# A change to a kernel

A Trainium2 kernel in raw Bass. Each change is traced through the code before it is run; then its result is given, and at the end why.

## The inputs

From the reference program:

~~~python
kernel_name = 'mk_xattn_ffn_d2_seqx_r4_5405a5'
~~~

The reference program's inputs, by name, type and shape:

~~~text
x: float32 [16, 100, 512]
ctx_512: float32 [16, 361, 128]
L0_xattn_Wq: float32 [2048, 512]
L0_xattn_w_kc_q: float32 [16, 128, 384]
L0_xattn_w_kc_kv: float32 [16, 128, 128]
L0_xattn_W_qr: float32 [16, 384, 64]
L0_xattn_W_kr: float32 [16, 128, 64]
L0_xattn_Wo: float32 [512, 2048]
L0_ffn_w_gate_up: float32 [4096, 512]
L0_ffn_w_proj: float32 [512, 2048]
L1_xattn_Wq: float32 [512, 512]
L1_xattn_Wkv_expand: float32 [1024, 128]
L1_xattn_Wout: float32 [512, 512]
L1_ffn_gate_weight: float32 [32, 512]
L1_ffn_gate_up_proj: float32 [32, 384, 512]
L1_ffn_down_proj: float32 [32, 512, 192]
L1_ffn_layer_alpha: float32 []
~~~

## The kernel

This version passes the check below. Parts that the changes do not touch are left out, as marked.

~~~python
from contextlib import ExitStack
import numpy as np
import concourse.bass as bass
from concourse import mybir
ALU = mybir.AluOpType
ACT = mybir.ActivationFunctionType
AX = mybir.AxisListType.X
F32 = mybir.dt.float32
F16 = mybir.dt.float16
BF16 = mybir.dt.bfloat16
P = 128
BATCH, SEQ, DIM = 16, 100, 512
# ... lines 13 to 17 left out
KEYS, DC = 361, 128
# ... lines 19 to 25 left out
NEXP, INTER, TOPK, TAU = 32, 192, 8, 0.05
# ... lines 27 to 31 left out
    def __init__(self, core, name, per=1, depth=0):
# ... lines 33 to 35 left out
    def after(self, n, part=None):
# ... lines 37 to 40 left out
    def __init__(self, core, name, slots, per, depth=0):
# ... lines 42 to 98 left out
    def __init__(self, core, ctx, tag, group, banks=2):
        self.core, self.group, self.tag = core, group, tag
# ... lines 101 to 192 left out
def prepare(core, w):
    nc = core.nc
    core.gate = (w["gateT"], w["alpha"])
# ... lines 196 to 210 left out
    with ExitStack() as ctx:
# ... lines 212 to 217 left out
        parts = core.sb(ctx, "kv_parts_sb", [P, 2, 4, 3, DC], F16)
# ... lines 219 to 236 left out
        with nc.Block() as block:
            @block.sync
            def _(sp):
# ... lines 240 to 243 left out
                def save_context(b, p):
                    sp.wait_ge(lo.sem, lo.after(b))
                    sp.dma_start(core.kv_parts[b], parts[:, p].rearrange("p q j d -> p (q j d)")
# ... lines 247 to 303 left out
            def _(pe):
# ... lines 305 to 330 left out
                for ring in (lat_turned, turned):
                    ring.start(pe)
# ... lines 333 to 342 left out
            def _(act):
                def context_hi(i, b, p):
                    act.wait_ge(saved[p].sem, saved[p].room(i))
                    act.wait_ge(roped.sem, roped.after(b))
                    nc.scalar.activation(parts[:, p, 0], r[:, p], ACT.Copy).then_inc(hi.sem, 1)
                    act.wait_ge(turned.sem, turned.after(b))
                    nc.scalar.activation(lat_parts[:, p, 0, :], lat_cols(p), ACT.Copy).then_inc(hi.sem, 1)
                    nc.scalar.activation(parts[:, p, 2], key_cols(p), ACT.Copy).then_inc(hi.sem, 1)
# ... lines 351 to 376 left out
            def _(dve):
                def context_lo(b, p):
                    dve.wait_ge(hi.sem, hi.after(b, 1))
                    nc.vector.tensor_tensor(parts[:, p, 1], r[:, p], parts[:, p, 0], ALU.subtract
# ... lines 381 to 384 left out
                    nc.vector.tensor_tensor(parts[:, p, 3], key_cols(p), parts[:, p, 2], ALU.subtract
# ... lines 386 to 430 left out
        self.nc, self.core, D = core.nc, core, self.D
# ... lines 432 to 482 left out
def attention0(core, w_ternary, ln_next):
# ... lines 484 to 503 left out
    with ExitStack() as ctx:
# ... lines 505 to 533 left out
        with nc.Block() as block:
# ... lines 535 to 560 left out
            def _(pe):
                def queries(c, hp):
# ... lines 563 to 572 left out
                    for j, (w, a, k) in enumerate(terms):
# ... lines 574 to 576 left out
                def against_keys(c, hp):
# ... lines 578 to 586 left out
                    for j, (w, part) in enumerate(terms):
# ... lines 588 to 592 left out
                def scores(c, s, e):
# ... lines 594 to 602 left out
                    for hh in range(2 * e, 2 * e + 2):
                        for j, (a, k) in enumerate(((0, 2), (1, 2), (0, 3))):
# ... lines 605 to 623 left out
                def values(c, s):
# ... lines 625 to 631 left out
                    for j, (u, k, a) in enumerate(terms):
# ... lines 633 to 640 left out
                def output(c, i, first=0, last=HALF):
# ... lines 642 to 648 left out
                    spread_at = {n * HALF // len(units): u for n, u in enumerate(units)}
# ... lines 650 to 728 left out
            def _(act):
# ... lines 730 to 770 left out
                for c in range(NCH):
# ... lines 772 to 808 left out
                    else:
                        for m, units in enumerate(((3, 4, 5), (6, 7, 8), (9, 10, 11), ())):
# ... lines 811 to 929 left out
        self.core, self.nc, D = core, core.nc, self.D
# ... lines 931 to 1020 left out
    core.split_gu = nc.dram_tensor("split_gu", [PAIRS, P, KT, 2 * 2 * 2 * INTER], F16, kind="Internal").ap()
    core.split_d = nc.dram_tensor("split_d", [PAIRS, P, 2, 3 * DIM], F16, kind="Internal").ap()
# ... lines 1023 to 1254 left out
class Banks:
    def __init__(self, core, ctx, name, n, order):
        self.ps = core.banks(ctx, name, n)
        self.free = [core.sem(f"{name}{k}_free") for k in range(n)]
        self.place = {use: divmod(k, n) for k, use in enumerate(order)}
# ... lines 1260 to 1310 left out
def attention1(core, ln_all):
# ... lines 1312 to 1314 left out
    core.mask = core.hT_lo[0:SEQ, 0, 0:BATCH * NEXP].rearrange("p (b e) -> p b e", e=NEXP)
# ... lines 1316 to 1331 left out
    core.xtab = nc.dram_tensor("xtab", [ROWS, XCOLS], F32, kind="Internal").ap()
    core.acc = [nc.dram_tensor(f"acc{k}", [ROWS, DIM], F32, kind="Internal").ap() for k in range(2)]
# ... lines 1334 to 1340 left out
    with ExitStack() as ctx:
# ... lines 1342 to 1385 left out
        with nc.Block() as block:
# ... lines 1387 to 1419 left out
            def _(pe):
# ... lines 1421 to 1424 left out
                def sum_up(out, terms):
                    for n, (w, a) in enumerate(terms):
# ... lines 1427 to 1445 left out
                def scores(b):
# ... lines 1447 to 1458 left out
                    for m in range(KT):
                        for i, (a, k) in enumerate(((0, 0), (1, 0), (0, 1))):
# ... lines 1461 to 1474 left out
                def values(b):
# ... lines 1476 to 1479 left out
                    for m in range(KT):
                        for i, (w, a) in enumerate(((0, 0), (0, 1), (1, 0))):
# ... lines 1482 to 1673 left out
            def _(dve):
# ... lines 1675 to 1677 left out
                for n, (out, a, b, scale) in enumerate(((wq, 0, KT, W1_Q), (wkv, 2 * KT, 2 * KT + 2, W1_KV),
# ... lines 1679 to 1879 left out
NB = 4
GU_COLS = KT * 2 * INTER
RING = 2 * GU_COLS + 5 * DIM
# ... lines 1883 to 1887 left out
NX, NACC, NO = 8, 2, 3
class ExpertWeights:
    def __init__(self, core, ctx):
        self.core, self.nc = core, core.nc
        self.ring = core.sb(ctx, "ring", [P, NB * RING], F16)
        self.w_in = Slots(core, "expert_in", NB, per=96)
    def load(self, sp, e):
        core, q, x, r = self.core, e // 2, e % 2, e % NB * RING
        d, h = r + 2 * GU_COLS, P // 2
        sem = self.w_in[e % NB].sem
        main, tail = core.split_d[q][:, :, x * DIM:(x + 1) * DIM], core.split_d[q][x * h:(x + 1) * h, :, 2 * DIM:3 * DIM]
        def pair(rows, col, n):
            return self.ring[rows, d + col * DIM:d + (col + n) * DIM]
        sp.dma_start(self.ring[:, r:d].rearrange("p (k n) -> p k n", k=KT),
                     core.split_gu[q].rearrange("p k (e n) -> p k e n", e=2)[:, :, x, :]).then_inc(sem, 16)
        sp.dma_start(pair(slice(0, P), 0, 2).rearrange("p (h n) -> p h n", h=2), main).then_inc(sem, 16)
        sp.dma_start(pair(slice(0, h), 2, 2).rearrange("p (h n) -> p h n", h=2), tail).then_inc(sem, 16)
        sp.dma_start(pair(slice(h, P), 2, 1), main[0:h, 0, :]).then_inc(sem, 16)
        sp.dma_start(pair(slice(0, h), 4, 1), main[h:P, 0, :]).then_inc(sem, 16)
        sp.dma_start(pair(slice(h, P), 4, 1), tail[:, 0, :]).then_inc(sem, 16)
def route(core, t, ew, ln):
# ... lines 1909 to 1915 left out
    consts = core.sem("route_consts")
    mask = core.mask
    core.slots = core.sb(core.whole, "slot_rows", [P, TABLE], mybir.dt.int32)
    core.sources = core.sb(core.whole, "slot_sources", [P, TABLE], mybir.dt.int32)
    core.xg = core.sb(core.whole, "xg", [P, NX, XCOLS], F32)
    core.tile_tab = core.sb(core.whole, "tile_tab", [1, TABLE // GROUP, 3, GROUP], mybir.dt.int32)
    core.end_tab = core.sb(core.whole, "end_tab", [1, NEXP], mybir.dt.int32)
    core.ident_h = core.sb(core.whole, "ident_h", [P, P], F16)
    with ExitStack() as ctx:
# ... lines 1925 to 1939 left out
        after = core.sb(ctx, "tile_after", [NEXP, TILES], BF16)
# ... lines 1941 to 1946 left out
        listf = core.sb(ctx, "slots_f", [P, 2, TILES], F32)
        rank_ps = core.banks(ctx, "rank_ps", 1)[0]
        cnt_ps = core.banks(ctx, "count_ps", 1)[0]
        list_ps = core.banks(ctx, "list_ps", 1)[0]
        rank = rank_ps[0:SEQ, :].rearrange("p (b e) -> p b e", e=NEXP)
        countT = cnt_ps[0:NEXP, 0:P]
        base_end = cnt_ps[:, P:P + 2 * NEXP]
        end_col = cnt_ps[0:NEXP, 3 * P:3 * P + 1]
        expert_row = cnt_ps[0:1, 2 * P - 64:2 * P - 64 + TILES]
        slot_list = list_ps[:, 0:TILES]
        assert 2 * NEXP <= P - 64 and 2 * P - 64 + TILES <= 3 * P
        def one_hot(out, n, of):
            return nc.vector.tensor_tensor(out, iota8[:, 0:n, :], of.unsqueeze(1).to_broadcast([SEQ, n, TOPK]),
                                           ALU.is_equal)
        with nc.Block() as block:
            @block.sync
            def _(sp):
                for e in range(NB):
                    ew.load(sp, e)
            @block.tensor
            def _(pe):
                pe.wait_ge(consts, 1)
                for b in range(BATCH):
                    last = nc.tensor.matmul(countT, mask[:, b, :], ones[0:SEQ, :], start=(b == 0), stop=(b == BATCH - 1))
                last.then_inc(counted, 1)
                nc.tensor.matmul(rank, core.unseen[:, 0, :], mask[:, :, :], start=True, stop=False,
                                 skip_group_check=True)
                for b in range(BATCH - 1):
                    later = BATCH - 1 - b
                    last = nc.tensor.matmul(rank[:, b + 1:BATCH, :], ones[0:SEQ, 0:SEQ],
                                            mask[:, b:b + 1, :].to_broadcast([SEQ, later, NEXP]),
                                            start=False, stop=(b == BATCH - 2), skip_group_check=True)
                last.then_inc(counted, 1)
                pe.wait_ge(chain, TILES_STEP)
                pe.wait_ge(consts, TRI_MADE)
                nc.tensor.matmul(base_end, cnt_b[:, :], tri[:, :, :].rearrange("p h e -> p (h e)"), start=True, stop=True)
                nc.tensor.matmul(end_col, tri[:, 1, :], cnt_b[:, 0:1], start=True, stop=True).then_inc(based, 1)
                pe.wait_ge(chain, AFTER_STEP)
                nc.tensor.matmul(expert_row, ones[0:NEXP, 0:1], after[:, :], start=True, stop=True).then_inc(placed, 1)
                for b in range(BATCH):
                    pe.wait_ge(rank_hot.sem, rank_hot.after(b))
                    pe.wait_ge(tile_id.sem, tile_id.after(b))
                    for k in range(TOPK):
                        n = b * TOPK + k
                        last = nc.tensor.matmul(slot_list, hot_j[:, b % OH, :, k], hot_id[:, b % OH, k, :],
                                                start=(n == 0), stop=(n == NU - 1))
                    last.then_inc(hot_used.sem, 1)
            @block.scalar
            def _(act):
                nc.scalar.activation(core.ident_h[:, :], core.ident[:, :], ACT.Copy)
                act.wait_ge(consts, ROUTE_CONSTS)
                for b in range(BATCH):
                    act.wait_ge(tile_hot.sem, tile_hot.after(b))
                    if b >= OH:
                        act.wait_ge(hot_used.sem, hot_used.after(b - OH))
                    nc.scalar.activation(hot_id[:, b % OH], hot_q[:, b % OH].rearrange("p n k -> p k n"), ACT.Copy,
                                         scale=token[:, b:b + 1]).then_inc(tile_id.sem, 1)
            @block.gpsimd
            def _(pool):
                n = [0]
                def const(ins):
                    n[0] += 1
                    ins.then_inc(consts, 1)
                const(nc.gpsimd.memset(ones[:, :], 1.0))
                const(nc.gpsimd.tensor_copy(tri[:, 0, :], core.unseen[0:NEXP, 0, 0:NEXP]))
                pool.wait_ge(consts, n[0])
                const(nc.gpsimd.tensor_tensor(tri[:, 1, :], tri[:, 0, :], core.ident_b[0:NEXP, 0:NEXP], ALU.add))
                assert n[0] == TRI_MADE
                const(nc.gpsimd.iota(spread[:, 0, :, :], [[1, 2], [1, NEXP]], base=0, channel_multiplier=0,
                                     allow_small_or_imprecise_dtypes=True))
                const(nc.gpsimd.iota(endT[:, 0:1], [[0, 1]], base=1, channel_multiplier=1,
                                     allow_small_or_imprecise_dtypes=True))
                const(nc.gpsimd.iota(tile_of[:, :], [[1, TILES]], base=0, channel_multiplier=0,
                                     allow_small_or_imprecise_dtypes=True))
                pool.wait_ge(consts, n[0])
                const(nc.gpsimd.tensor_copy(iota8[:, :, :], tile_of[0:SEQ, :].unsqueeze(2).to_broadcast([SEQ, TILES, TOPK])))
                const(nc.gpsimd.memset(tiles[:, :, :], 0.0))
                const(nc.gpsimd.iota(token[:, :], [[SEQ, BATCH]], base=1, channel_multiplier=1,
                                     allow_small_or_imprecise_dtypes=True))
                const(nc.gpsimd.iota(spare[:, :], [[0, 1]], base=TOK + 1, channel_multiplier=1,
# ... lines 2027 to 2033 stand in the diff
                def done(ins):
                    n[0] += 1
                    ins.then_inc(chain, 1)
                    dve.wait_ge(chain, n[0])
                def tt(out, a, b, op):
                    done(nc.vector.tensor_tensor(out, a, b, op))
                def ts(out, a, x, y, op0, op1=None):
                    if op1 is None:
                        done(nc.vector.tensor_scalar(out, a, x, None, op0))
                    else:
                        done(nc.vector.tensor_scalar(out, a, x, y, op0, op1))
                dve.wait_ge(counted, 1)
                ts(cnt[:, 0, :], countT, (P - 1) / 2.0, 1.0 / P, ALU.add, ALU.mult)
                ts(cnt[:, 1, :], cnt[:, 0, :], ROUND, None, ALU.add)
                ts(cnt_b[:, :], cnt[:, 1, :], ROUND, 1.0, ALU.subtract, ALU.max)
                assert n[0] == TILES_STEP
                dve.wait_ge(based, 1)
                dve.wait_ge(consts, ROUTE_CONSTS)
                ts(room[:, :], base_end[:, 2 * NEXP - 1:2 * NEXP], -1.0 / NEXP, TILES / NEXP, ALU.mult, ALU.add)
                ts(endT[:, 1:2], endT[:, 0:1], room[0:NEXP, 0:1], ROUND, ALU.mult, ALU.add)
                done(nc.vector.scalar_tensor_tensor(endT[:, 2:3], endT[:, 1:2], ROUND, end_col, ALU.subtract, ALU.add))
                ts(spread[:, 1, :, :], spread[:, 0, :, :], room[:, 0:1], ROUND, ALU.mult, ALU.add)
                done(nc.vector.scalar_tensor_tensor(spread[:, 1, :, :], spread[:, 1, :, :], ROUND,
                                                    base_end.rearrange("p (h e) -> p h e", h=2), ALU.subtract, ALU.add))
                ts(shift[:, :], spread[0:SEQ, 1, 0, :], -float(P), FAR, ALU.mult, ALU.add)
                ts(core.end_tab[:, :], spread[0:1, 1, 1, :], 1.0, None, ALU.add)
                ts(after[:, :], tile_of[0:NEXP, :], endT[:, 2:3], None, ALU.is_ge)
                assert n[0] == AFTER_STEP
                dve.wait_ge(counted, 2)
                tt(sel[:, :, :], shift[:, :].unsqueeze(1).to_broadcast([SEQ, BATCH, NEXP]), rank, ALU.subtract)
                tt(sel[:, :, :], sel[:, :, :], mask[:, :, :], ALU.mult)
                for b in range(BATCH):
                    nc.vector.max(z8[:, b, :], sel[:, b, :]).then_inc(z_top, 1)
                dve.wait_ge(z_top, BATCH)
                ts(pos, z8, -1.0, FAR, ALU.mult, ALU.add)
                ts(q, pos, -(P - 1) / 2.0, 1.0 / P, ALU.add, ALU.mult)
                ts(q, q, ROUND, None, ALU.add)
                ts(q, q, ROUND, None, ALU.subtract)
                ts(q16[:, :, :], q, 0.0, None, ALU.add)
                done(nc.vector.scalar_tensor_tensor(j8, q, -float(P), pos, ALU.mult, ALU.add))
                ts(j16[:, :, :], j8, 0.0, None, ALU.add)
                assert n[0] == PLACE_STEP
                for b in range(BATCH):
                    if b >= OH:
                        dve.wait_ge(tile_id.sem, tile_id.after(b - OH))
                    one_hot(hot_q[:, b % OH], TILES, q16[:, b, :]).then_inc(tile_hot.sem, 1)
                    if b >= OH:
                        dve.wait_ge(hot_used.sem, hot_used.after(b - OH))
                    one_hot(hot_j[:, b % OH], P, j16[:, b, :]).then_inc(rank_hot.sem, 1)
                    if b == 1:
                        dve.wait_ge(placed, 1)
                        e, f, g = (tiles[:, k, 0:TILES] for k in range(3))
                        ts(e, expert_row, NEXP - 1.0, None, ALU.min)
                        ts(f, e, -(NB - 1) / 2.0, 1.0 / NB, ALU.add, ALU.mult)
                        ts(f, f, ROUND, None, ALU.add)
                        ts(f, f, ROUND, None, ALU.subtract)
                        done(nc.vector.scalar_tensor_tensor(g, f, -float(NB), e, ALU.mult, ALU.add))
                        def table(k):
                            return core.tile_tab[:, :, k, :]
                        def grouped(k):
                            return tiles[:, k, :].rearrange("p (a g) -> p a g", g=GROUP)
                        ts(table(0), grouped(2), float(RING), None, ALU.mult)
                        ts(table(1), grouped(0), 1.0, None, ALU.add)
                        ts(table(2), grouped(0), float(DIM), None, ALU.add)
                dve.wait_ge(hot_used.sem, hot_used.after(BATCH - 1))
                ts(listf[:, 1, :], slot_list, 0.0, 2.0 * ROWS, ALU.is_equal, ALU.mult)
                tt(listf[:, 1, :], listf[:, 1, :], slot_list, ALU.add)
                ts(core.sources[:, 0:TILES], listf[:, 1, :], -1.0, None, ALU.add)
                ts(listf[:, 0, :], slot_list, 0.0, spare[:, 0:1], ALU.is_equal, ALU.mult)
                tt(listf[:, 0, :], listf[:, 0, :], slot_list, ALU.add)
                ts(core.slots[:, 0:TILES], listf[:, 0, :], -1.0, None, ALU.add)
ROUTE_CONSTS = 10
TRI_MADE = 3
TILES_STEP = 3
AFTER_STEP = TILES_STEP + 8
PLACE_STEP = AFTER_STEP + 9
def experts(core, t, ew, out):
    nc = core.nc
    x_in = Slots(core, "slots_in", NX, per=16)
    x_turned, x_copied = Steps(core, "x2_turned"), Steps(core, "x2_copied")
# ... lines 2114 to 2122 left out
    with ExitStack() as ctx:
# ... lines 2124 to 2142 left out
        with nc.Block() as block:
            @block.sync
            def _(sp):
                down.start(sp)
                for e in range(NEXP):
                    sp.wait_ge(ew.w_in[e % NB].sem, ew.w_in[e % NB].after(e // NB))
                    sp.sem_inc(w_ready, 1)
                    if e >= 2 and e - 2 + NB < NEXP:
                        end = sp.value_load(core.end_tab[0:1, e - 2:e - 1], min_val=1, max_val=TILES + 1)
                        sp.wait_ge(down.sem, end)
                        ew.load(sp, e - 2 + NB)
# ... lines 2154 to 2157 left out
                    for a in range(NACC):
                        sp.dma_start(total[a][:, piece(k)], flat(core.acc[a][0:TOK, :])[:, piece(k)]
                                     ).then_inc(back[k].sem, 16)
                for k in range(PARTS):
                    sp.wait_ge(summed, k + 1)
                    sp.dma_start(flat(out.rearrange("b s d -> (b s) d"))[:, piece(k)], total[0][:, piece(k)]
                                 ).then_inc(stored, 16)
                sp.wait_ge(stored, 16 * PARTS)
            @block.gpsimd
            def _(pool):
                def gather(i):
                    if i >= NX:
                        pool.wait_ge(x_turned.sem, x_turned.after(i - NX))
                    nc.gpsimd.indirect_dma_start(
                        out=xg[:, i % NX, :], out_offset=None, in_=core.xtab[:, :],
                        in_offset=bass.IndirectOffsetOnAxis(ap=core.sources[:, i:i + 1], axis=0),
                        bounds_check=ROWS - 1, oob_is_err=False).then_inc(x_in[i % NX].sem, 16)
                def scatter(i):
                    pool.wait_ge(weighed.sem, weighed.after(i))
                    if i >= NACC:
                        o = i - NACC
                        pool.wait_ge(put[o % NO].sem, put[o % NO].after(o // NO))
                    nc.gpsimd.indirect_dma_start(
                        out=core.acc[i % NACC][:, :],
                        out_offset=bass.IndirectOffsetOnAxis(ap=core.slots[:, i:i + 1], axis=0),
                        in_=rows[:, i % NO, :], in_offset=None, bounds_check=ROWS - 1, oob_is_err=True,
                        compute_op=ALU.add).then_inc(put[i % NO].sem, 16)
                for i in range(NX):
                    gather(i)
                for i in range(TILES):
                    scatter(i)
                    if i + NX < TILES:
                        gather(i + NX)
            @block.tensor
            def _(pe):
                place = {}
                def turn_x(i):
                    pe.wait_ge(x_in[i % NX].sem, x_in[i % NX].after(i // NX))
                    if i >= 2:
                        pe.wait_ge(x_copied.sem, x_copied.after(i - 2))
                    parts = xg[:, i % NX, 0:DIM].bitcast(F16)
                    for k in range(2 * KT):
                        last = nc.tensor.transpose(half(x_ps[i % 2], 2 * KT)[:, k, :], parts[:, k * P:(k + 1) * P],
                                                   core.ident_h[:, :])
                    last.then_inc(x_turned.sem, 1)
                def ring(i, col, n, parts=P):
                    return ew.ring[0:parts, bass.ds(place[i][0] + col, n)]
                TERMS = [(k, w, a) for k in range(KT) for w, a in ((0, 0), (0, 1), (1, 0))]
                def load_place(i):
                    _, regs = nc.values_load_multi_w_load_instructions(
                        core.tile_tab[0:1, i // GROUP, 0:2, :].rearrange("p k g -> p (k g)"),
                        engines=[mybir.EngineType.PE], min_val=0, max_val=(NB - 1) * RING,
                        skip_runtime_bounds_check_because="made from an expert's number modulo the ring's slots")
                    for g in range(GROUP):
                        place[i + g] = [regs[g], regs[GROUP + g]]
                def check_place(i):
                    place[i][1] = nc.s_assert_within(place[i][1], 1, NEXP)
                def up(i, terms):
                    if terms[0] == TERMS[0]:
                        pe.wait_ge(x_copied.sem, x_copied.after(i))
                        if i >= 2:
                            pe.wait_ge(made.sem, made.after(i - 2))
                        pe.wait_ge(w_ready, place[i][1])
                    for k, w, a in terms:
                        last = nc.tensor.matmul(g_ps[i % 2][:, 0:2 * INTER], xT[:, i % 2, a * KT + k, :],
                                                ring(i, (2 * k + w) * 2 * INTER, 2 * INTER),
                                                start=((k, w, a) == TERMS[0]), stop=((k, w, a) == TERMS[-1]))
                    if terms[-1] == TERMS[-1]:
                        last.then_inc(gu.sem, 1)
                def turn_h(i):
                    pe.wait_ge(h_lo.sem, h_lo.after(i))
                    if i >= 2:
                        pe.wait_ge(h_copied.sem, h_copied.after(i - 2))
                    out_ = half(h_ps[i % 2], 3)
                    both = hc[:, i % 2].rearrange("p h n -> p (h n)")
                    for pair in range(3):
                        last = nc.tensor.transpose(out_[:, pair, :], both[:, pair * P:(pair + 1) * P], core.ident_h[:, :])
                    last.then_inc(h_turned.sem, 1)
                def downs(i):
                    pe.wait_ge(h_copied.sem, h_copied.after(i))
# ... lines 2238 to 2244 stand in the diff
                load_place(0)
                check_place(0)
                turn_x(0)
                for i in range(TILES + 2):
                    if i >= 2:
                        downs(i - 2)
                    if i + 1 < TILES:
                        turn_x(i + 1)
                    if i < TILES:
                        up(i, TERMS[0:6])
                    if 1 <= i < TILES + 1:
                        turn_h(i - 1)
                    if i < TILES:
                        up(i, TERMS[6:9])
                    if i + 1 < TILES:
                        if (i + 1) % GROUP == 0:
                            load_place(i + 1)
                        check_place(i + 1)
                    if i < TILES:
                        up(i, TERMS[9:12])
            @block.scalar
            def _(act):
                col = {}
                def silu(i):
                    act.wait_ge(gu.sem, gu.after(i))
                    if i >= 2:
                        act.wait_ge(made.sem, made.after(i - 2))
                    nc.scalar.activation(sg[:, i % 2, :], g_ps[i % 2][:, 0:INTER], ACT.Silu, scale=1.0 / W2
                                         ).then_inc(gated.sem, 1)
                def high(i):
                    act.wait_ge(made.sem, made.after(i))
                    if i >= 2:
                        act.wait_ge(h_turned.sem, h_turned.after(i - 2))
                    nc.scalar.activation(hc[:, i % 2, 0, :], hf[:, i % 2, :], ACT.Copy).then_inc(h_hi.sem, 1)
                def copy_h(i):
                    act.wait_ge(h_turned.sem, h_turned.after(i))
                    if i >= 2:
                        act.wait_ge(down.sem, down.after(i - 2))
                    nc.scalar.activation(hT[:, i % 2], half(h_ps[i % 2], 3), ACT.Copy).then_inc(h_copied.sem, 1)
                def weigh(i):
                    if i % GROUP == 0:
                        _, regs = nc.values_load_multi_w_load_instructions(
                            core.tile_tab[0:1, i // GROUP, 2, :], engines=[mybir.EngineType.Activation],
                            min_val=0, max_val=DIM + NEXP - 1,
                            skip_runtime_bounds_check_because="made from an expert's number, at most NEXP - 1")
                        for g in range(GROUP):
                            col[i + g] = regs[g]
                    act.wait_ge(down.sem, down.after(i))
                    if i >= NO:
                        act.wait_ge(put[i % NO].sem, put[i % NO].after(i // NO - 1))
                    scale = xg[:, i % NX, bass.ds(col[i], 1)]
                    nc.scalar.activation(rows[:, i % NO, :], d_ps[i % 2][:, :], ACT.Copy, scale=scale
                                         ).then_inc(weighed.sem, 1)
                for i in range(TILES + 2):
                    if i >= 2:
                        weigh(i - 2)
                    if 1 <= i < TILES + 1:
                        copy_h(i - 1)
                    if i < TILES:
                        silu(i)
                        high(i)
            @block.vector
            def _(dve):
                def copy_x(i):
                    dve.wait_ge(x_turned.sem, x_turned.after(i))
                    if i >= 2:
                        dve.wait_ge(gu.sem, gu.after(i - 2))
                    nc.vector.tensor_copy(xT[:, i % 2], half(x_ps[i % 2], 2 * KT)).then_inc(x_copied.sem, 1)
                def product(i):
                    dve.wait_ge(gated.sem, gated.after(i))
                    if i >= 2:
                        dve.wait_ge(h_lo.sem, h_lo.after(i - 2))
                    nc.vector.scalar_tensor_tensor(hf[:, i % 2, :], sg[:, i % 2, :], 1.0 / W2,
                                                   g_ps[i % 2][:, INTER:2 * INTER], ALU.mult, ALU.mult
                                                   ).then_inc(made.sem, 1)
                def low(i):
                    dve.wait_ge(h_hi.sem, h_hi.after(i))
                    nc.vector.tensor_tensor(hc[:, i % 2, 1, :], hf[:, i % 2, :], hc[:, i % 2, 0, :], ALU.subtract
                                            ).then_inc(h_lo.sem, 1)
                copy_x(0)
# ... lines 2325 to 2341 left out
def build(nc, t, out):
    with ExitStack() as whole:
        core = Core(nc, whole)
        core.kv_parts = nc.dram_tensor("kv_parts", [BATCH, P, 4 * 3 * DC], F16, kind="Internal").ap()
        core.lat_parts = nc.dram_tensor("lat_parts", [P, 2, TOK], F16, kind="Internal").ap()
        core.ternary = nc.dram_tensor("ternary", [P, UNITS, DIM], BF16, kind="Internal").ap()
        core.combine = nc.dram_tensor("combine", [NEXP, TOK], F32, kind="Internal").ap()
        core.x_rows = core.sb(whole, "x_rows", [SEQ, BATCH, DIM], F32)
        core.hT_hi = core.sb(whole, "hT_hi", [P, KT, TOK], F16)
        core.hT_lo = core.sb(whole, "hT_lo", [P, KT, TOK], F16)
        core.ident = core.sb(whole, "ident", [P, P], F32)
        core.ident_b = core.sb(whole, "ident_b", [P, P], BF16)
        core.gsum = core.sb(whole, "gsum", [P, P], BF16)
        core.unseen = core.sb(whole, "unseen", [SEQ, 4, SEQ], BF16)
        core.causal = core.sb(whole, "causal", [SEQ, 4, SEQ], BF16)
        core.ones = core.sb(whole, "ones", [P, 1], F32)
        core.made = core.sem("const_made")
        core.descend = core.sb(whole, "descend", [SEQ, NEXP], F32)
# ... lines 2360 to 2379 left out
        core.accT = core.sb(whole, "accT", [P, KT, TOK], F32)
        ew = ExpertWeights(core, whole)
        route(core, t, ew, ln3)
        experts(core, t, ew, out)
# ... lines 2384 to 2421 left out
~~~

## The check

Each version is built for the chip and then run in the instruction-level simulator with its race detector on. The run must end, and the outputs must be finite and agree with the reference within bounds. A version can fail by a data race, a semaphore race, a deadlock, NaN or inf, wrong values, a read of memory that it has not written, or a refusal by the build. The simulator fills memory that was never written with NaN and refuses most reads of bytes that still belong to an earlier tile. The race detector takes semaphore waits and drains, with what follows from them, as order. Queue order serves between TensorE's matmuls and transposes, except in the row-tile case below; on another engine it does not order a compute instruction's write after an earlier compute instruction's read, whatever the distance. It also counts as data races, when nothing orders them, two engines on one PSUM bank and 32-partition quadrant, reads included; two matmuls from different row tiles of one tiling mode into one bank and quadrant; and two Pool instructions in which different Q7 cores both read or both write the same 16 partitions, the cores being counted from each operand's start partition. A wait on an engine's compute instruction covers its earlier compute instructions. Most reads of SBUF or PSUM bytes last written under another tensor's name are refused, padding included.

## Change 1, to the kernel above

~~~diff
--- before.py
+++ after.py
@@ -2027,7 +2027,9 @@
                                      allow_small_or_imprecise_dtypes=True))
                 assert n[0] == ROUTE_CONSTS
                 nc.gpsimd.memset(core.xg[:, :, :], 0.0).then_inc(consts, 1)
-                pool.wait_ge(consts, ROUTE_CONSTS + 1)
+                below = ew.ring[P // 2:P, :].rearrange("p (n c) -> p n c", n=NB)
+                nc.gpsimd.memset(below[:, :, 2 * GU_COLS + 3 * DIM:2 * GU_COLS + 4 * DIM], 0.0).then_inc(consts, 1)
+                pool.wait_ge(consts, ROUTE_CONSTS + 2)
             @block.vector
             def _(dve):
                 n = [0]
@@ -2238,7 +2240,7 @@
                     if i >= 2:
                         pe.wait_ge(weighed.sem, weighed.after(i - 2))
                     D = 2 * GU_COLS
-                    for n, (pair, col, parts) in enumerate(((0, 0, P), (0, 1, P), (1, 2, P), (1, 3, P // 2), (2, 4, P))):
+                    for n, (pair, col, parts) in enumerate(((0, 0, P), (0, 1, P), (1, 2, P), (1, 3, P), (2, 4, P))):
                         last = nc.tensor.matmul(d_ps[i % 2][:, :], hT[0:parts, i % 2, pair, :],
                                                 ring(i, D + col * DIM, DIM, parts), start=(n == 0), stop=(n == 4))
                     last.then_inc(down.sem, 1)
~~~

### Trace

1. The diff, hunk by hunk.
- Hunk 1, Pool block of `route`: adds the view `below` over partitions 64..127 of `ew.ring`, a memset of columns `2 * GU_COLS + 3 * DIM` to `2 * GU_COLS + 4 * DIM` in each of the `NB` slots, one more increment of `consts`, and a final wait of `ROUTE_CONSTS + 2`.
- Hunk 2, `downs` in `experts`: the fourth matmul (pair 1, col 3) contracts over `P` partitions instead of `P // 2`. It touches `hT[0:128, i % 2, 1, :]`, `ring` and `d_ps[i % 2]`.

2. Shapes. `KT` is left out; `hT_hi` is `[P, KT, TOK]` with `DIM` 512, which gives `KT` = 4. Then `GU_COLS` = 1536 and `RING` = 3072 + 2560 = 5632. `below` is [64, 4, 5632] in fp16. The memset covers columns 4608..5119 of each slot: ring columns 4608..5119 for slot 0, 15872..16383 for slot 2, 21504..22015 for slot 3, inside 22528. The operand is SBUF, which Pool can write, and the rearrange splits only the free dimension. No space is added.

3. Does a DMA of `ew.load` write the same bytes? With `d = r + 3072` and `h = 64`, the six destinations per slot are:
- `ring[:, r:d]`, all partitions, before col 0;
- `pair(slice(0, P), 0, 2)`, cols 0 and 1;
- `pair(slice(0, h), 2, 2)`, cols 2 and 3, partitions 0..63 only;
- `pair(slice(h, P), 2, 1)`, col 2, partitions 64..127;
- `pair(slice(0, h), 4, 1)` and `pair(slice(h, P), 4, 1)`, col 4.

Col 3 on partitions 64..127 is written by none. The first four loads run with no wait against Pool, but on disjoint bytes. The reloads for experts 4..31 use the same pattern, so the zeros last.

4. Counts on `consts`. Ten `const` calls give 10, the `xg` memset 11, the new memset 12. The assert stands before both and holds. PE waits for 1 and 3. At 1 only the `ones` memset has been counted, and Pool's own wait for 2 is unchanged. ACT and DVE wait for `ROUTE_CONSTS` = 10. Can the new increment help meet 10? After Pool's wait for 6, increments 7..10 are issued with no wait, followed by 11 and now 12. The Trainium skill, GPSIMD Engine Reference, says each Q7 core starts the next instruction when its own share is done, and an instruction completes when all eight cores have signalled, idle ones included. Each core takes the instructions in turn, so the twelfth cannot complete before the tenth. The final wait asks for the total of 12, which only all twelve increments meet.

5. Neighbours on Pool. The preceding instruction is the memset of `core.xg[:, :, :]`, partitions 0..127, with no wait before the new memset. The two tensors share no bytes. The check also counts two Pool instructions in which different Q7 cores both write the same 16 partitions, with cores counted from each operand's start partition. Does that apply?
- `xg` starts at partition 0: core 0 writes 0..15, core 4 writes 64..79, core 7 writes 112..127.
- `below` starts at partition 64: core 0 writes 64..79, core 1 writes 80..95, core 3 writes 112..127.

Partitions 64..79 are thus written by core 4 in the first memset and by core 0 in the second; likewise core 5 against 1, 6 against 2, 7 against 3.

6. Is there order between them? The last Pool wait before the pair is `pool.wait_ge(consts, n[0])` at 6, ahead of the `iota8` copy. The next is `pool.wait_ge(consts, ROUTE_CONSTS + 2)`, after both. The same skill page warns that consecutive Pool instructions are no barrier between the Q7 cores. Every other printed Pool output slice starts at partition 0, so this is the first shifted operand in the block. The writes to `iota8`, `token` and `spare` are also unordered with it. The rule names partitions, not bytes, so the pair counts as a data race on every schedule.

7. The matmul of hunk 2. Both operands now have 128 partitions from 0, as in the other four terms. `copy_h` writes all of `hT[:, i % 2]`, and `downs` waits on `h_copied.after(i)`. The upper half of pair 1 holds columns 192..255 of `both`, the start of the low part, finite values. Times the zeros they add nothing, so the sum in `d_ps` is unchanged for tile 0, a middle tile and the last. The bytes read were written under the name `ring`. Pool waits for 12 before the `route` block ends; the barrier at the block's end is not printed.

8. Weighing. Addresses, counts and values close in steps 2, 3, 4 and 7. The one open fault is steps 5 and 6, met in `route` before any expert matmul runs. The doubt is whether the detector needs shared bytes as well; the rule as stated does not. The forecast is a data race between the `xg` memset and the new memset on Pool.

Verdict before the run: it fails with a data race (chance of passing: 22 in 100).

### Result

The version failed with a data race.

~~~text
RaceCondition: Serialization hazard (Pool instruction with Q7 core 4 writing SBUF partitions 64-79 then Pool instruction with Q7 core 0 writing SBUF partitions 64-79): the earlier instruction is Pool instruction #219 and engine Pool is only synchronized with Pool instructions through #214 when the current instruction issues; two Q7 cores both reading, or both writing, the same 16 SBUF partitions at the same time can corrupt data and hang the Pool engine (seen on trn2 hardware). Make the Pool engine wait for the earlier instruction's completion before it issues the current one.
Earlier instruction:
I-17808 :  PL Memset out=[dt.float32@xg_set:[[4352, 128], [1, 4352]]] mode=Const constant=0  update:S[route_consts]++1
Current instruction:
I-17809 :  PL Memset out=[dt.float16@ring_set+1446400:[[22528, 64], [5632, 4], [1, 512]]] mode=Const constant=0  update:S[route_consts]++1
~~~

## Trying a fix

Steps 5 and 6 found it. Instruction #219 is the `xg` memset, whose core 4 writes partitions 64-79; the added `ring` memset starts at 64, so its core 0 writes them too. Pool is synchronized only through #214. A wait between the two memsets is missing.

~~~diff
--- before.py
+++ after.py
@@ -2028,4 +2028,5 @@
                 assert n[0] == ROUTE_CONSTS
                 nc.gpsimd.memset(core.xg[:, :, :], 0.0).then_inc(consts, 1)
+                pool.wait_ge(consts, ROUTE_CONSTS + 1)
                 below = ew.ring[P // 2:P, :].rearrange("p (n c) -> p n c", n=NB)
                 nc.gpsimd.memset(below[:, :, 2 * GU_COLS + 3 * DIM:2 * GU_COLS + 4 * DIM], 0.0).then_inc(consts, 1)
~~~

Only eleven increments of `consts` are issued before the new wait, so 11 means that all of them have landed, including those of the `iota8`, `token` and `spare` writes. The shifted memset then follows every earlier Pool write. Its own increment is the twelfth and meets the final wait, so no deadlock arises. The remaining risk is a fault hidden later, in the 128-partition read of `ring`; steps 3 and 7 make that unlikely. Chance of passing: 93 in 100.

The patched version passed the check.

The run confirms that the wait at 11 closes the fault and that no second fault lay behind it, in the simulator only, as the patched version was not run on a chip. It cures the fault: the second memset starts only after the first has completed. It gives up the overlap of the two memsets and keeps the whole change. The printed lines show no other Pool operand that starts away from partition 0.

## Why change 1 failed

The check's rule decides: two Q7 cores may not write the same 16 partitions unordered, cores being counted from each operand's start partition, whether or not bytes are shared. Before the change the printed Pool operands started at partition 0, so each core kept its partitions from one instruction to the next.

The message says such overlap can corrupt data and hang Pool on trn2. The Trainium skill, GPSIMD Engine Reference, confirms that consecutive Pool instructions are no barrier.

The trace in hindsight. Steps 5 and 6 decided it.

The result settles step 8's doubt: the detector needs no shared bytes, since `xg_set` and `ring_set` are different tensors. It also confirms step 2's sizes (22528, 5632, 512), whose `KT` = 4 was inferred from printed shapes, its own line being left out.

The patched version keeps the 128-partition matmul and the twelfth increment, so steps 3 and 7 and the counts of step 4 hold in the simulator. There the wait at 11 ensures that the twelfth increment cannot precede the tenth, so the run does not test step 4's argument for it. Step 7 rested on the order at the block's end, which is not printed. Step 6's remark on `iota8`, `token` and `spare` is covered by the same wait; the message names only the `xg` pair.

To carry over. When a change adds a Pool compute instruction whose operand starts at another partition than the operands of other Pool instructions near it, count the Q7 cores from each start partition. Where different cores both read or both write the same 16 partitions, look for a completion wait between the two instructions, even when the tensors share no bytes and other Pool instructions stand between them.
